# A change to a kernel

A Trainium2 kernel in Tile for eight cores. Each change is traced through the code before it is run; then its result is given, and at the end why.

## The inputs

From the reference program:

~~~python
kernel_name = 'mk_xattn_ffn_d1_seqx_r4_3fc444'
~~~

The reference program's inputs, by name, type and shape, before any split over the cores:

~~~text
x: bfloat16 [128, 128, 256]
ctx_1024: bfloat16 [128, 128, 256]
L0_xattn_Wq: bfloat16 [256, 256]
L0_xattn_Wk: bfloat16 [256, 256]
L0_xattn_Wv: bfloat16 [256, 256]
L0_xattn_lambda_q1: bfloat16 [8]
L0_xattn_lambda_q2: bfloat16 [8]
L0_xattn_lambda_k1: bfloat16 [8]
L0_xattn_lambda_k2: bfloat16 [8]
L0_ffn_gate_w: bfloat16 [16, 256]
L0_ffn_w_gate: bfloat16 [16, 256, 128]
L0_ffn_w_up: bfloat16 [16, 256, 128]
L0_ffn_w_down: bfloat16 [16, 128, 256]
L0_ffn_ws_gate: bfloat16 [256, 128]
L0_ffn_ws_up: bfloat16 [256, 128]
L0_ffn_ws_down: bfloat16 [128, 256]
~~~

## The kernel

This version passes the check below.

~~~python
from collections import deque
import concourse.bass as bass
import concourse.tile as tile
from concourse import mybir
from concourse.replica_groups import CoreAddress, get_dma_mask_from_physical, logical_to_physical_core_id
BF = mybir.dt.bfloat16
F16 = mybir.dt.float16
F32 = mybir.dt.float32
U32 = mybir.dt.uint32
I32 = mybir.dt.int32
ACT = mybir.ActivationFunctionType
ALU = mybir.AluOpType
AX = mybir.AxisListType
P = 128
NB = 16
D = 256
NE = 16
GROUPS = [[2 * g, 2 * g + 1] for g in range(8)]
R_LO = 1e-30
CHUNKS = [list(range(0, 7)), list(range(7, 16))]
def input_shard_spec():
    s = ("core_a", "core_b", "hbm")
    return {"x": (s, None, None), "ctx_1024": (s, None, None)}
def to_rank0(arm):
    phys = logical_to_physical_core_id(arm.logical - arm.logical % 8, arm.pa.node_id)
    a = CoreAddress.from_physical(phys)
    return a.pnc, a.rid, get_dma_mask_from_physical(arm.pa.phys, phys)
def kernel(tc, ins, outs):
    nc = tc.nc
    out = outs[0]
    x_in, ctx_in = ins["x"], ins["ctx_1024"]
    from contextlib import ExitStack
    with ExitStack() as es:
        ET = mybir.EngineType
        es.enter_context(tc.manual_schedule(engines={ET.PE, ET.Activation, ET.DVE, ET.Pool}))
        cp = es.enter_context(tc.tile_pool(name="const", bufs=1))
        pp = es.enter_context(tc.tile_pool(name="persist", bufs=1))
        wk = es.enter_context(tc.tile_pool(name="work", bufs=2))
        es_att = ExitStack()
        dp = es.enter_context(tc.tile_pool(name="dram", bufs=1, space=bass.MemoryType.DRAM))
        ps_sc = es.enter_context(tc.tile_pool(name="ps_sc", bufs=4, space=bass.MemoryType.PSUM))
        ps_av = es.enter_context(tc.tile_pool(name="ps_av", bufs=2, space=bass.MemoryType.PSUM))
        ps_ms = es.enter_context(tc.tile_pool(name="ps_ms", bufs=2, space=bass.MemoryType.PSUM))
        ap_ = es_att.enter_context(tc.tile_pool(name="attn", bufs=1))
        wa = es_att.enter_context(tc.tile_pool(name="wattn", bufs=2))
        def ms(name, dt=F32, parts=P):
            return ps_ms.tile([parts, 512 if dt == F32 else 1024], dt, tag="ms", name=name)
        x_sb = pp.tile([P, NB, D], BF, name="x_sb")
        ctx_sb = ap_.tile([P, NB, D], BF, name="ctx_sb")
        wnat = {nm: ap_.tile([P, 2, D], BF, name="nat" + nm) for nm in ("Wq", "Wk", "Wv")}
        def ldx(gi, qx_, qc_):
            lo, hi = GROUPS[gi][0], GROUPS[gi][-1] + 1
            qx_.dma_start(x_sb[:, lo:hi, :], x_in[lo:hi].rearrange("b t d -> t b d"))
            qc_.dma_start(ctx_sb[:, lo:hi, :], ctx_in[lo:hi].rearrange("b t d -> t b d"))
        def ldw(nm, q):
            q.dma_start(wnat[nm][:], ins["L0_xattn_" + nm][:, :].rearrange("(c p) i -> p c i", p=P))
        ldx(0, nc.sync, nc.scalar)
        ldw("Wq", nc.sync)
        ldw("Wk", nc.scalar)
        ldw("Wv", nc.sync)
        lv = ap_.tile([P, 4, 8], BF, name="lv")
        for i, nm in enumerate(("lambda_q1", "lambda_k1", "lambda_q2", "lambda_k2")):
            nc.scalar.dma_start(lv[:, i, :], ins["L0_xattn_" + nm].rearrange("(o n) -> o n", o=1).to_broadcast([P, 8]))
        ldx(1, nc.sync, nc.sync)
        ldx(2, nc.sync, nc.sync)
        gnat = ap_.tile([NE, D], BF, name="gnat")
        nc.sync.dma_start(gnat[:], ins["L0_ffn_gate_w"][:, :])
        wgu = [cp.tile([P, NE + 1, 2, P], BF, name=f"wgu{z}") for z in range(2)]
        wd = cp.tile([P, NE + 1, D], BF, name="wd")
        wd_warm = wnat["Wq"][:, 0, :]
        ones = cp.tile([P, P], BF, name="ones")
        nc.vector.memset(ones[:], 1.0)
        onesh = cp.tile([P, P], F16, name="onesh")
        nc.vector.memset(onesh[:], 1.0)
        ident = cp.tile([P, P], BF, name="ident")
        nc.gpsimd.affine_select(ident[:], ones[:], pattern=[[1, P]], compare_op=ALU.is_equal, fill=0.0, base=0, channel_multiplier=-1)
        identh = cp.tile([P, P], F16, name="identh")
        nc.gpsimd.affine_select(identh[:], onesh[:], pattern=[[1, P]], compare_op=ALU.is_equal, fill=0.0, base=0, channel_multiplier=-1)
        mh = cp.tile([P, 4], F32, name="mh")
        nc.vector.memset(mh[:], -0.5)
        Va = ap_.tile([P, 8, NE, 17], BF, name="Va")
        nc.vector.memset(Va[:, :, :, 16:17], 1.0)
        Qx = [pp.tile([P, 8, 2, 256], BF, name=f"Qx{i}") for i in range(3)]
        nc.vector.memset(Qx[0][:], 0.0)
        nc.gpsimd.memset(Qx[1][:], 0.0)
        nc.vector.memset(Qx[2][:], 0.0)
        su = cp.tile([P, P], BF, name="su")
        lti = cp.tile([NE, NE], BF, name="lti")
        io = cp.tile([P, NE], F32, name="io")
        iot = cp.tile([NE, 40], F32, name="iot")
        zt = cp.tile([P, D], F16, name="zt")
        jm = cp.tile([P, 8], F32, name="jm")
        WT = {}
        def wtrans(nm):
            wt = cp.tile([P, 2, D], BF, name="T" + nm)
            pt = ms("ptw", BF)
            for kk in range(2):
                for c in range(2):
                    nc.tensor.transpose(pt[:, kk * D + c * P:kk * D + (c + 1) * P], wnat[nm][:, c, kk * P:(kk + 1) * P], ident[:])
            if nm == "Wv":
                nc.vector.tensor_copy(wt[:].rearrange("p k d -> p (k d)"), pt[:, 0:512])
            else:
                nc.scalar.copy(
                    wt[:].rearrange("p k (g i j) -> p (k g) i j", i=8, j=8),
                    pt[:, 0:512].rearrange("p (g j i) -> p g i j", i=8, j=8))
            WT[nm] = wt
        def late_setup():
            nc.vector.memset(zt[:], 0.0)
            nc.gpsimd.affine_select(su[:], ones[:], pattern=[[1, P]], compare_op=ALU.is_gt, fill=0.0, base=0, channel_multiplier=-1)
            yield
            nc.gpsimd.affine_select(lti[:], ones[0:NE, 0:NE], pattern=[[1, NE]], compare_op=ALU.is_ge, fill=0.0, base=0, channel_multiplier=-1)
            nc.gpsimd.iota(io[:], pattern=[[1, NE]], base=0, channel_multiplier=0, allow_small_or_imprecise_dtypes=True)
            nc.gpsimd.iota(iot[:], pattern=[[P, 40]], base=0, channel_multiplier=0, allow_small_or_imprecise_dtypes=True)
            nc.vector.reduce_sum(jm[:], ident[:].rearrange("p (a j) -> p j a", j=8), axis=AX.X)
            yield
        def late_loads():
            hold = lambda ap: nc.gpsimd.memset(ap, 0.0)
            for gi in range(3, len(GROUPS)):
                b0 = GROUPS[gi][0]
                hold(x_sb[0:1, b0, 0:1])
                hold(ctx_sb[0:1, b0, 0:1])
                ldx(gi, nc.sync, nc.sync)
                yield from rest(3)
            for h in range(2):
                for z, nm in ((0, "w_gate"), (1, "w_up")):
                    yield from rest(3)
                    hold(wgu[z][0:1, 8 * h, 0, 0:1])
                    nc.sync.dma_start(wgu[z][:, 8 * h:8 * h + 8, :, :].rearrange("p e c m -> p e (c m)"), ins["L0_ffn_" + nm][8 * h:8 * h + 8].rearrange("e (p c) m -> p e (c m)", c=2))
                yield from rest(3)
                hold(wd[0:1, 8 * h, 0:1])
                nc.sync.dma_start(wd[:, 8 * h:8 * h + 8, :], ins["L0_ffn_w_down"][8 * h:8 * h + 8].rearrange("e m h -> m e h"))
            yield from rest(2)
            for t in (wgu[0][0:1, NE, 0, 0:1], wgu[1][0:1, NE, 0, 0:1], wd[0:1, NE, 0:1]):
                hold(t)
            nc.sync.dma_start(wgu[0][:, NE, :, :].rearrange("p c m -> p (c m)"), ins["L0_ffn_ws_gate"][:, :].rearrange("(p c) m -> p (c m)", c=2))
            nc.sync.dma_start(wgu[1][:, NE, :, :].rearrange("p c m -> p (c m)"), ins["L0_ffn_ws_up"][:, :].rearrange("(p c) m -> p (c m)", c=2))
            nc.sync.dma_start(wd[:, NE, :], ins["L0_ffn_ws_down"][:, :])
            for c2 in range(2):
                for q in range(0, TMs[c2], 8):
                    yield from rest(6)
                    n = min(8, TMs[c2] - q)
                    nc.gpsimd.dma_start(xsd[c2][P * q:P * (q + n), :].rearrange("(p s) d -> p s d", p=P), zt[:].unsqueeze(1).to_broadcast([P, n, D]))
        x1 = pp.tile([P, NB, D], F32, name="x1")
        xn2 = pp.tile([P, NB, D], F16, name="xn2")
        xn2T = pp.tile([P, 2, NB * P], F16, name="xn2T")
        ob = xn2[:].bitcast(BF)
        st1 = pp.tile([P, NB, 6], F32, name="st1")
        mv1 = pp.tile([P, NB, 2], F32, name="mv1")
        ve1 = pp.tile([P, NB], F32, name="ve1")
        nm1 = pp.tile([P, NB], F32, name="nm1")
        nm2 = pp.tile([P, NB], F32, name="nm2")
        rs1 = pp.tile([P, NB], F32, name="rs1")
        st2 = pp.tile([P, NB, 6], F32, name="st2")
        mv2 = pp.tile([P, NB, 2], F32, name="mv2")
        ve2 = pp.tile([P, NB], F32, name="ve2")
        rs2 = pp.tile([P, NB], F32, name="rs2")
        Rall = pp.tile([P, NB, 32], F32, name="Rall")
        lamn = cp.tile([P, 1], F32, name="lamn")
        gwT = cp.tile([P, 2, NE], BF, name="gwT")
        def small_setup():
            lp = ap_.tile([P, 2, 8], F32, name="lp")
            nc.vector.tensor_mul(lp[:, 0, :], lv[:, 0, :], lv[:, 1, :])
            nc.vector.tensor_mul(lp[:, 1, :], lv[:, 2, :], lv[:, 3, :])
            ls = ap_.tile([P, 2], F32, name="ls")
            nc.vector.reduce_sum(ls[:], lp[:], axis=AX.X)
            le = ap_.tile([P, 2], F32, name="le")
            nc.scalar.activation(le[:], ls[:], ACT.Exp)
            nc.vector.tensor_sub(lamn[:], le[:, 1:2], le[:, 0:1])
            nc.vector.tensor_scalar(lamn[:], lamn[:], -0.8, None, ALU.add)
            yield
            pt = ms("ptg", BF)
            for kk in range(2):
                nc.tensor.transpose(pt[:, kk * NE:(kk + 1) * NE], gnat[:].rearrange("p (d two) -> p two d", two=2)[:, kk, :], ident[0:NE, 0:NE])
            nc.vector.tensor_copy(gwT[:], pt[:, 0:2 * NE].rearrange("p (k e) -> p k e", k=2))
            yield
        G = {}
        live = [0]
        done = [-1]
        tail = [False]
        def acq(n=1):
            while live[0] + n > 2:
                yield
            live[0] += n
        def rel(n=1):
            live[0] -= n
        slots = {"t": 4, "c": 4, "g": 1, "sc": 4, "xn": 6, "av": 2}
        def take(k, n=1):
            while slots[k] < n:
                yield
            slots[k] -= n
        def drop():
            if not tail[0]:
                yield
                yield
            live[0] -= 1
            yield
        def rest(n):
            for _ in range(n):
                yield
        xnr = {}
        def ln(gi):
            grp = GROUPS[gi]
            n = len(grp)
            b0 = grp[0]
            gs = slice(b0, b0 + n)
            for b in grp:
                nc.vector.bn_stats(st1[:, b, :], x_sb[:, b, :])
                nc.vector.bn_aggr(mv1[:, b, :], st1[:, b, :])
                yield
            nc.vector.tensor_scalar(ve1[:, gs], mv1[:, gs, 1], 1e-5, None, ALU.add)
            if gi:
                yield from rest(2)
            nc.gpsimd.tensor_tensor(rs1[:, gs], ve1[:, gs], mh[:, 0:n], ALU.pow)
            yield from rest(3 if gi else 1)
            nc.vector.scalar_tensor_tensor(nm1[:, gs], mv1[:, gs, 0], -1.0, rs1[:, gs], ALU.mult, ALU.mult)
            yield from take("xn", 2)
            if gi:
                yield from rest(2)
            xns = []
            for b in grp:
                xn = wa.tile([P, D], F16, bufs=6, name="xn")
                (nc.vector if gi == 0 and b % 2 else nc.gpsimd).tensor_scalar(xn[:], x_sb[:, b, :], rs1[:, b:b + 1], nm1[:, b:b + 1], ALU.mult, ALU.add)
                xns.append(xn)
                yield
            if gi:
                yield from rest(4)
            xnr[gi] = xns
            yield
        def prep(gi):
            grp = GROUPS[gi]
            n = len(grp)
            b0 = grp[0]
            xT = wa.tile([P, 2, n * P], F16, tag="xT", name="xT")
            cT = wa.tile([P, 2, n * P], BF, tag="cT", name="cT")
            for h in range(0, n, 2):
                yield from acq()
                pt = ms("ptc", BF)
                for i in range(2):
                    for kk in range(2):
                        nc.tensor.transpose(pt[:, (kk * 2 + i) * P:(kk * 2 + i + 1) * P], ctx_sb[:, b0 + h + i, kk * P:(kk + 1) * P], ident[:])
                yield
                nc.vector.tensor_copy(cT[:, :, h * P:(h + 2) * P], pt[:, 0:512].rearrange("p (k t) -> p k t", k=2))
                yield from drop()
            while gi not in xnr:
                yield
            xns = xnr.pop(gi)
            for h in range(0, n, 2):
                yield from acq()
                pt = ms("ptx", F16)
                for i in range(2):
                    for kk in range(2):
                        nc.tensor.transpose(pt[:, (kk * 2 + i) * P:(kk * 2 + i + 1) * P], xns[h + i][:, kk * P:(kk + 1) * P], identh[:])
                yield
                nc.vector.tensor_copy(xT[:, :, h * P:(h + 2) * P], pt[:, 0:512].rearrange("p (k t) -> p k t", k=2))
                slots["xn"] += 2
                yield from drop()
            while done[0] < gi - 3:
                yield
            qx = Qx[gi % 3]
            QT = wa.tile([P, 2, n * P], BF, tag="QT", name="QT")
            KT = wa.tile([P, 2, n * P], BF, bufs=3, tag="KT", name="KT")
            for w, src, dst in ((WT["Wq"], xT, QT), (WT["Wk"], cT, KT)):
                yield from acq()
                pq = ms("pq").rearrange("p (c t) -> p c t", c=2)
                for c in range(2):
                    for kk in range(2):
                        nc.tensor.matmul(pq[:, c, 0:n * P], w[:, kk, c * P:(c + 1) * P], src[:, kk, :], start=(kk == 0), stop=(kk == 1))
                yield
                if gi == 0:
                    for c in range(2):
                        nc.vector.tensor_copy(dst[:, c, :], pq[:, c, 0:n * P])
                else:
                    nc.vector.tensor_copy(dst[:], pq[:, :, 0:n * P])
                yield from drop()
                if dst is QT:
                    for j in range(8):
                        (nc.scalar if gi == 0 and j % 2 else nc.sync).dma_start(qx[bass.ds(j, 16, step=8), j, :, :], QT[bass.ds(j, 16, step=8), :, :])
            for h in range(0, n, 2):
                yield from acq()
                pv = ms("pv")
                for i in range(2):
                    for kk in range(2):
                        nc.tensor.matmul(pv[:, i * D:(i + 1) * D], cT[:, kk, (h + i) * P:(h + i + 1) * P], WT["Wv"][:, kk, :], start=(kk == 0), stop=(kk == 1))
                yield
                for i in range(2):
                    nc.scalar.copy(Va[:, (b0 + h + i) % 8, :, 0:16], pv[:, i * D:(i + 1) * D].rearrange("p (h d) -> p h d", d=16))
                yield from drop()
            for bi, b in enumerate(grp):
                G[b] = (qx, KT, bi)
        cur = {}
        def scores(b, c, rr):
            qx, KT, bi = G[b]
            if c == 0 and rr == 0:
                cur[b] = (wa.tile([P, 32, P], BF, name="E"), wa.tile([P, 32, 16], F32, name="A"))
            E = cur[b][0]
            scs = []
            for r in range(2):
                sc = ps_sc.tile([P, 512], F32, tag="sc", name="sc")
                scs.append((r, sc))
                lo = 64 * r
                nc.tensor.matmul(
                    sc[:].rearrange("p (j t) -> p j t", j=4),
                    KT[lo:lo + 64, c, bi * P:(bi + 1) * P],
                    qx[lo:lo + 64, 4 * rr:4 * rr + 4, c, bi * P:(bi + 1) * P],
                    start=True, stop=True)
            for r, sc in scs:
                s0 = c * 16 + r * 8 + rr * 4
                nc.scalar.activation(E[:, s0:s0 + 4, :], sc[:].rearrange("p (j t) -> p j t", t=P), ACT.Exp, scale=0.35355339059327373)
        avt = {}
        def avs(b, c, rr):
            E, A = cur[b]
            va = Va[:, b % 8]
            if rr == 0:
                avt[b, c] = ps_av.tile([P, 512], F32, tag="av", name="av")
            av = avt[b, c][:, 0:272].rearrange("p (s d) -> p s d", d=17)
            for s in [*range(4 * rr, 4 * rr + 4), *range(8 + 4 * rr, 12 + 4 * rr)]:
                nc.tensor.matmul(av[:, s, :], E[:, c * 16 + s, :], va[:, c * 8 + s // 2, :], start=True, stop=True)
            nc.tensor.matmul(avt[b, c][:, 272:512], ident[:], wd_warm[:, 0:240], start=True, stop=True)
        def norm(b, c):
            A = cur[b][1]
            av = avt.pop((b, c))[:, 0:272].rearrange("p (s d) -> p s d", d=17)
            cs = slice(c * 16, c * 16 + 16)
            nc.vector.reciprocal(Rall[:, b, cs], av[:, :, 16])
            nc.vector.tensor_tensor(A[:, cs, :], av[:, :, 0:16], Rall[:, b, cs].unsqueeze(2).to_broadcast([P, 16, 16]), ALU.mult)
        posted = [-1]
        def post(b):
            A = cur.pop(b)[1]
            Av = A[:].rearrange("p (h two) d -> p h two d", two=2)
            yield
            t1 = wa.tile([P, 16, 16], F32, name="t1")
            nc.vector.scalar_tensor_tensor(t1[:], Av[:, :, 1, :], lamn[:, 0:1], Av[:, :, 0, :], ALU.mult, ALU.add)
            yield
            last = b >= NB - 2
            (nc.vector if last else nc.gpsimd).tensor_tensor(x1[:, b, :], t1[:].rearrange("p h d -> p (h d)"), x_sb[:, b, :], ALU.add)
            yield from rest(1 if last else 4)
            nc.vector.bn_stats(st2[:, b, :], x1[:, b, :])
            nc.vector.bn_aggr(mv2[:, b, :], st2[:, b, :])
            nc.vector.tensor_scalar(ve2[:, b:b + 1], mv2[:, b, 1:2], 1e-5, None, ALU.add)
            yield from rest(1 if last else 2)
            nc.gpsimd.tensor_tensor(rs2[:, b:b + 1], ve2[:, b:b + 1], mh[:, 0:1], ALU.pow)
            yield from rest(2 if last else 3)
            nc.vector.scalar_tensor_tensor(nm2[:, b:b + 1], mv2[:, b, 0:1], -1.0, rs2[:, b:b + 1], ALU.mult, ALU.mult)
            yield from rest(1)
            nc.gpsimd.tensor_scalar(xn2[:, b, :], x1[:, b, :], rs2[:, b:b + 1], nm2[:, b:b + 1], ALU.mult, ALU.add)
            yield from rest(2 if last else 4)
            yield from acq()
            pt = ms("pt2", F16)
            for kk in range(2):
                nc.tensor.transpose(pt[:, kk * P:(kk + 1) * P], xn2[:, b, :].rearrange("p (d two) -> p two d", two=2)[:, kk, :], identh[:])
            yield
            nc.vector.tensor_copy(xn2T[:, :, b * P:(b + 1) * P], pt[:, 0:256].rearrange("p (k t) -> p k t", k=2))
            posted[0] = b
            yield from drop()
        def slow_batch(i):
            one = lambda t: t[:, bass.ds(i, 1), :].rearrange("p a d -> p (a d)")
            sw = lambda shape, dt, name: wa.tile(shape, dt, bufs=1, name="slow_" + name)
            xn = sw([P, D], F16, "xn")
            nc.vector.tensor_scalar(xn[:], one(x_sb), rs1[:, bass.ds(i, 1)], nm1[:, bass.ds(i, 1)], ALU.mult, ALU.add)
            xTs, cTs = sw([P, 2, P], F16, "xT"), sw([P, 2, P], BF, "cT")
            for src, dst, dt, idn in ((xn[:], xTs, F16, identh), (one(ctx_sb), cTs, BF, ident)):
                pt = ms("slow_pt", dt)
                for kk in range(2):
                    nc.tensor.transpose(pt[:, kk * P:(kk + 1) * P], src[:, kk * P:(kk + 1) * P], idn[:])
                nc.vector.tensor_copy(dst[:].rearrange("p k t -> p (k t)"), pt[:, 0:256])
            QTs, KTs = sw([P, 2, P], BF, "QT"), sw([P, 2, P], BF, "KT")
            for w, src, dst in ((WT["Wq"], xTs, QTs), (WT["Wk"], cTs, KTs)):
                for c in range(2):
                    pq = ms("slow_pq")
                    for kk in range(2):
                        nc.tensor.matmul(pq[:, 0:P], w[:, kk, c * P:(c + 1) * P], src[:, kk, :], start=(kk == 0), stop=(kk == 1))
                    nc.vector.tensor_copy(dst[:, c, :], pq[:, 0:P])
            pv = ms("slow_pv")
            for kk in range(2):
                nc.tensor.matmul(pv[:, 0:D], cTs[:, kk, :], WT["Wv"][:, kk, :], start=(kk == 0), stop=(kk == 1))
            va = sw([P, NE, 17], BF, "va")
            nc.vector.memset(va[:], 1.0)
            nc.vector.tensor_copy(va[:, :, 0:16], pv[:, 0:D].rearrange("p (h d) -> p h d", d=16))
            A = wk.tile([P, 32, 16], F32, tag="sil", name="slow_A")
            for c in range(2):
                for r in range(4):
                    lo, s0, j0 = 64 * (r // 2), c * 16 + r * 4, 4 * (r % 2)
                    sc = ms("slow_sc")
                    qm = sw([P, 4, P], BF, "qm")
                    for j in range(4):
                        nc.vector.tensor_scalar(qm[:, j], QTs[:, c, :], jm[:, j0 + j:j0 + j + 1], None, ALU.mult)
                    for j in range(4):
                        nc.tensor.matmul(sc[:, j * P:(j + 1) * P], qm[lo:lo + 64, j, :], KTs[lo:lo + 64, c, :], start=True, stop=True)
                    scv = sc[:].rearrange("p (j k) -> p j k", j=4)
                    mx = sw([P, 4], F32, "mx")
                    nc.vector.reduce_max(mx[:], scv, axis=AX.X)
                    df = wk.tile([P, 4, P], F32, tag="sila", bufs=1, name="slow_df")
                    nc.vector.tensor_tensor(df[:], scv, mx[:].unsqueeze(2).to_broadcast([P, 4, P]), ALU.subtract)
                    e = sw([P, 4, P], BF, "e")
                    nc.scalar.activation(e[:], df[:], ACT.Exp, scale=0.35355339059327373)
                    pt = ms("slow_et", BF)
                    for j in range(4):
                        nc.tensor.transpose(pt[:, j * P:(j + 1) * P], e[:, j, :], ident[:])
                    eT = sw([P, 4, P], BF, "eT")
                    nc.vector.tensor_copy(eT[:].rearrange("p j t -> p (j t)"), pt[:, 0:512])
                    av = ms("slow_av")
                    for j in range(4):
                        nc.tensor.matmul(av[:, j * 17:(j + 1) * 17], eT[:, j, :], va[:, (s0 + j) // 2, :], start=True, stop=True)
                    avv = av[:, 0:68].rearrange("p (j d) -> p j d", d=17)
                    rc = sw([P, 4], F32, "rc")
                    nc.vector.reciprocal(rc[:], avv[:, :, 16])
                    nc.vector.tensor_tensor(A[:, s0:s0 + 4, :], avv[:, :, 0:16], rc[:].unsqueeze(2).to_broadcast([P, 4, 16]), ALU.mult)
            Av = A[:].rearrange("p (h two) d -> p h two d", two=2)
            t1 = sw([P, 16, 16], F32, "t1")
            nc.vector.scalar_tensor_tensor(t1[:], Av[:, :, 1, :], lamn[:, 0:1], Av[:, :, 0, :], ALU.mult, ALU.add)
            xr = t1[:].rearrange("p h d -> p (h d)")
            nc.vector.tensor_tensor(xr, xr, one(x_sb), ALU.add)
            nc.vector.tensor_copy(one(x1), xr)
            st, mv, sm = sw([P, 6], F32, "st"), sw([P, 2], F32, "mv"), sw([P, 3], F32, "sm")
            nc.vector.bn_stats(st[:], xr)
            nc.vector.bn_aggr(mv[:], st[:])
            nc.vector.tensor_scalar(sm[:, 0:1], mv[:, 1:2], 1e-5, None, ALU.add)
            nc.gpsimd.tensor_tensor(sm[:, 1:2], sm[:, 0:1], mh[:, 0:1], ALU.pow)
            nc.vector.scalar_tensor_tensor(sm[:, 2:3], mv[:, 0:1], -1.0, sm[:, 1:2], ALU.mult, ALU.mult)
            xn = sw([P, D], F16, "xn2")
            nc.vector.tensor_scalar(xn[:], xr, sm[:, 1:2], sm[:, 2:3], ALU.mult, ALU.add)
            nc.vector.tensor_copy(one(xn2), xn[:])
            pt = ms("slow_p2", F16)
            for kk in range(2):
                nc.tensor.transpose(pt[:, kk * P:(kk + 1) * P], xn[:].rearrange("p (d two) -> p two d", two=2)[:, kk, :], identh[:])
            nc.vector.tensor_copy(xn2T[:, :, bass.ds(i * P, P)], pt[:, 0:256].rearrange("p (k t) -> p k t", k=2))
        def guard(ci):
            bs = CHUNKS[ci]
            b0, nb = bs[0], len(bs)
            while posted[0] < bs[-1]:
                yield
            R = Rall[:, b0:b0 + nb, :].rearrange("p b s -> p (b s)")
            gd = pp.tile([P, 4], F32, name=f"gd{ci}")
            okb = pp.tile([P, 1], BF, name=f"okb{ci}")
            nc.vector.tensor_reduce(gd[:, 0:1], R, axis=AX.X, op=ALU.min)
            nc.vector.tensor_reduce(gd[:, 1:2], R, axis=AX.X, op=ALU.max)
            nc.vector.tensor_scalar(gd[:, 2:3], gd[:, 0:1], R_LO, None, ALU.is_ge)
            nc.vector.tensor_scalar(gd[:, 3:4], gd[:, 1:2], 1e30, None, ALU.is_le)
            nc.vector.tensor_tensor(okb[:], gd[:, 2:3], gd[:, 3:4], ALU.mult)
            yield from slack()
            yield from acq()
            pf = ms("pf")
            nc.tensor.matmul(pf[0:1, 0:1], okb[:], ones[:, 0:1], start=True, stop=True)
            yield
            fl = pp.tile([1, 1], I32, name=f"fl{ci}")
            nc.vector.tensor_scalar(fl[:], pf[0:1, 0:1], 127.5, None, ALU.is_lt)
            rel()
            yield from slack()
            yield from take("g")
            yield from acq(2)
            fv = nc.values_load(fl[0:1, 0:1], engines=[ET.PE, ET.Activation, ET.DVE, ET.Pool, ET.SP], min_val=0, max_val=1, skip_runtime_bounds_check_because="the result of a comparison is 0 or 1")
            with tc.If(fv > 0):
                with tc.For_i(b0, b0 + nb) as i:
                    slow_batch(i)
            rel(2)
            slots["g"] += 1
            guarded.append(ci)
            yield
        guarded = []
        tiled = []
        fin_b = set()
        def slack():
            yield
            if not finish[0]:
                yield
        finish = [False]
        def gate(ci):
            bs = CHUNKS[ci]
            nb = len(bs)
            L = pp.tile([P, nb, NE], F32, name=f"L{ci}")
            M8 = pp.tile([P, nb, 8], F32, name=f"M8{ci}")
            I8 = pp.tile([P, nb, 8], U32, name=f"I8{ci}")
            yield from guard(ci)
            yield from acq()
            pl = ms("pl")
            for i, b in enumerate(bs):
                for kk in range(2):
                    nc.tensor.matmul(pl[:, i * NE:(i + 1) * NE], xn2T[:, kk, b * P:(b + 1) * P], gwT[:, kk, :], start=(kk == 0), stop=(kk == 1))
            yield
            nc.vector.tensor_copy(L[:].rearrange("p b e -> p (b e)"), pl[:, 0:nb * NE])
            rel()
            for i in range(nb):
                nc.vector.max(M8[:, i, :], L[:, i, :])
                if i % 3 == 2:
                    yield
            for i in range(nb):
                nc.vector.max_index(I8[:, i, :], M8[:, i, :], L[:, i, :])
                if i % 3 == 2:
                    yield
            If = pp.tile([P, nb, 2], F32, name=f"If{ci}")
            nc.vector.tensor_copy(If[:], I8[:, :, 0:2])
            m1 = pp.tile([P, nb, NE], BF, name=f"m1{ci}")
            m2 = pp.tile([P, nb, NE], BF, name=f"m2{ci}")
            iob = io[:].unsqueeze(1).to_broadcast([P, nb, NE])
            for m, i in ((m1, 0), (m2, 1)):
                nc.vector.tensor_tensor(m[:], iob, If[:, :, i:i + 1].to_broadcast([P, nb, NE]), ALU.is_equal)
            G["m", ci] = (m1, m2)
            sg = pp.tile([P, nb, 2], F32, name=f"sg{ci}")
            G["w", ci] = sg
            G["M8", ci] = M8
            yield
        def weights(ci):
            sg, M8 = G["w", ci], G["M8", ci]
            nb = len(CHUNKS[ci])
            nc.vector.tensor_scalar(sg[:], M8[:, :, 0:2], -1.0, 80.0, ALU.mult, ALU.min)
            yield
            nc.scalar.activation(sg[:], sg[:], ACT.Exp)
            if ci == 1:
                tail[0] = True
            yield
            nc.vector.tensor_scalar(sg[:], sg[:], 1.0, None, ALU.add)
            nc.vector.reciprocal(sg[:], sg[:])
            sm = pp.tile([P, nb], F32, name=f"sm{ci}")
            nc.vector.tensor_tensor(sm[:], sg[:, :, 0], sg[:, :, 1], ALU.add)
            yield
            nc.vector.tensor_scalar(sm[:], sm[:], 1e-20, None, ALU.add)
            nc.vector.reciprocal(sm[:], sm[:])
            nc.vector.scalar_tensor_tensor(sg[:], sm[:].unsqueeze(2).to_broadcast([P, nb, 2]), 2.5, sg[:], ALU.mult, ALU.mult)
            weighted.append(ci)
            yield
        weighted = []
        def glu(mm, n, h):
            if tail[0]:
                yield from take("sc", 2)
                pg, pu = [ps_sc.tile([P, 512], F32, tag="sc", name=nm) for nm in ("pg", "pu")]
                mm(0, pg)
                mm(1, pu)
                yield
                s = wk.tile([P, 512], BF, tag="sil", name="sil")
                nc.scalar.activation(s[:, 0:n], pg[:, 0:n], ACT.Silu)
                yield
                nc.vector.tensor_tensor(h, s[:, 0:n], pu[:, 0:n], ALU.mult)
                slots["sc"] += 2
            else:
                yield from take("g")
                yield from acq()
                pg = ms("pg")
                mm(0, pg)
                yield
                s = wk.tile([P, 512], F32, tag="sil", name="th")
                nc.scalar.activation(s[:, 0:n], pg[:, 0:n], ACT.Tanh, scale=0.5)
                yield
                a = wk.tile([P, 512], F32, tag="sila", bufs=1, name="sila")
                nc.vector.scalar_tensor_tensor(a[:, 0:n], s[:, 0:n], 1.0, pg[:, 0:n], ALU.add, ALU.mult)
                rel()
                yield
                yield from acq()
                pu = ms("pu")
                mm(1, pu)
                yield
                nc.vector.scalar_tensor_tensor(h, a[:, 0:n], 0.5, pu[:, 0:n], ALU.mult, ALU.mult)
                rel()
                slots["g"] += 1
            yield
        def shared(ci, hsh):
            bs = CHUNKS[ci]
            for i in range(0, len(bs), 4):
                n = min(4, len(bs) - i) * P
                t0 = bs[i] * P
                def mm(z, pz):
                    for kk in range(2):
                        nc.tensor.matmul(pz[:, 0:n], wgu[z][:, NE, kk, :], xn2T[:, kk, t0:t0 + n], start=(kk == 0), stop=(kk == 1))
                yield from glu(mm, n, hsh[:, i * P:i * P + n])
        TMs = [2 * len(c) + 15 for c in CHUNKS[:2]]
        xsd, yd = [], []
        for ci in range(2):
            xsd.append(dp.tile([TMs[ci] * P, D], F16, name=f"xsd{ci}"))
            yd.append(dp.tile([TMs[ci] * P, D], BF, name=f"yd{ci}"))
        def par(gens, width):
            act = []
            gens = deque(gens)
            while gens or act:
                if gens and len(act) < width:
                    act.append(gens.popleft())
                for g in list(act):
                    if next(g, "end") == "end":
                        act.remove(g)
                yield
        evr = {}
        loaded = [False]
        def tiles(ci, t0, n, xs, et, yv):
            yield from take("t")
            yield from acq()
            pt = ms("pxs", F16)
            for i in range(n):
                for kk in range(2):
                    nc.tensor.transpose(pt[:, (kk * 2 + i) * P:(kk * 2 + i + 1) * P], xs[:, t0 % 8 + i, :].rearrange("p (d two) -> p two d", two=2)[:, kk, :], identh[:])
            yield
            xsT = wk.tile([P, 2, 2 * P], F16, bufs=4, name="xsT")
            nc.vector.tensor_copy(xsT[:, :, 0:n * P], pt[:, 0:512].rearrange("p (k t) -> p k t", k=2)[:, :, 0:n * P])
            rel()
            yield
            yield from take("sc")
            g = ps_sc.tile([P, 2, 2 * P], F32, tag="sc", name="pgu")
            q0 = t0 - t0 % 8
            if (ci, q0) not in evr:
                _, evr[ci, q0] = nc.values_load_multi_w_load_instructions(et[0:1, q0:min(q0 + 8, TMs[ci])], engines=[ET.PE], min_val=0, max_val=NE - 1, skip_runtime_bounds_check_because="clamped to 15 by the min above and a count of true comparisons is never negative")
            ev = evr[ci, q0][t0 - q0:t0 - q0 + n]
            for z in range(2):
                for i in range(n):
                    for kk in range(2):
                        nc.tensor.matmul(g[:, z, i * P:(i + 1) * P], wgu[z][:, bass.ds(ev[i], 1), kk, :].rearrange("p a m -> p (a m)"), xsT[:, kk, i * P:(i + 1) * P], start=(kk == 0), stop=(kk == 1))
            yield
            s = wk.tile([P, 512], BF, tag="sil", name="sil")
            nc.scalar.activation(s[:, 0:n * P], g[:, 0, 0:n * P], ACT.Silu)
            yield
            h = wk.tile([P, 2 * P], BF, bufs=4, name="h")
            nc.vector.tensor_tensor(h[:, 0:n * P], s[:, 0:n * P], g[:, 1, 0:n * P], ALU.mult)
            slots["sc"] += 1
            yield
            yield from take("av")
            py = ps_av.tile([P, 512], F32, tag="av", name="py")
            for q in range(n):
                nc.tensor.matmul(py[:, q * D:(q + 1) * D], h[:, q * P:(q + 1) * P], wd[:, bass.ds(ev[q], 1), :].rearrange("p a h -> p (a h)"), start=True, stop=True)
            yield
            Y = wk.tile([P, 2, D], BF, bufs=4, name="Y")
            nc.scalar.copy(Y[:, 0:n, :], py[:, 0:n * D].rearrange("p (s d) -> p s d", d=D))
            slots["av"] += 1
            nc.sync.dma_start(yv[:, t0:t0 + n, :], Y[:, 0:n, :])
            slots["t"] += 1
            yield
        def comb(ci, i, b, slu, hsh):
            sg = G["w", ci]
            while not loaded[0]:
                yield
            if ci == 0:
                yield from rest(2 * i)
            yield from take("c")
            Yg = wk.tile([P, 2, D], BF, bufs=4, name="Yg")
            dg = wk.tile([P, 2, P], BF, bufs=4, name="dg")
            for k in range(2):
                nc.gpsimd.indirect_dma_start(Yg[:, k, :], None, yd[ci][:], bass.IndirectOffsetOnAxis(slu[:, k, i:i + 1], 0))
                nc.vector.tensor_scalar(dg[:, k, :], ident[:], sg[:, i, k:k + 1], None, ALU.mult)
                yield
            yield from rest(8 if ci == 0 else 3)
            yield from acq()
            po = ms("po")
            nc.tensor.matmul(po[:, 0:D], hsh[:, i * P:(i + 1) * P], wd[:, NE, :], start=True, stop=False)
            for k in range(2):
                nc.tensor.matmul(po[:, 0:D], dg[:, k, :], Yg[:, k, :], start=False, stop=(k == 1))
            yield
            nc.vector.tensor_tensor(ob[:, b, :], po[:, 0:D], x1[:, b, :], ALU.add)
            fin_b.add(b)
            slots["c"] += 1
            rel()
            yield
        def sparse(ci):
            bs = CHUNKS[ci]
            nb = len(bs)
            T = 2 * nb + 15
            yield from gate(ci)
            bg.append(weights(ci))
            m1, m2 = G["m", ci]
            M = pp.tile([P, nb, NE], BF, name=f"M{ci}")
            nc.vector.tensor_tensor(M[:], m1[:], m2[:], ALU.add)
            yield from slack()
            yield from acq()
            pc = ms("pc", parts=NE)
            for i in range(nb):
                nc.tensor.matmul(pc[:, 0:P], M[:, i, :], ones[:], start=(i == 0), stop=(i == nb - 1))
            yield
            md = pp.tile([NE, P], I32, name=f"md{ci}")
            nc.vector.tensor_scalar(md[:], pc[:, 0:P], 127.0, None, ALU.add)
            rel()
            nc.vector.tensor_scalar(md[:], md[:], -128, None, ALU.bitwise_and)
            nt = pp.tile([NE, P], BF, name=f"nt{ci}")
            nc.vector.tensor_copy(nt[:], md[:])
            yield from slack()
            yield from acq()
            pr = ms("pr")
            nc.tensor.matmul(pr[:, 0:nb * NE], su[:], M[:].rearrange("p b e -> p (b e)"), start=True, stop=False)
            for i in range(nb - 1):
                nc.tensor.matmul(pr[:, (i + 1) * NE:nb * NE].rearrange("p (b e) -> p b e", e=NE), ones[:], M[:, i:i + 1, :].to_broadcast([P, nb - 1 - i, NE]), start=False, stop=False)
            nc.tensor.matmul(pr[:, 0:nb * NE].rearrange("p (b e) -> p b e", e=NE), nt[:], su[0:NE, 0:NE].unsqueeze(1).to_broadcast([NE, nb, NE]), start=False, stop=True)
            yield
            prv = pr[:, 0:nb * NE].rearrange("p (b e) -> p b e", e=NE)
            sl = pp.tile([P, 2, nb], F32, name=f"sl{ci}")
            tmps = []
            for k, m in enumerate((m1, m2)):
                tmp = wk.tile([P, 9, NE], F32, name="tmp")
                nc.vector.tensor_tensor(tmp[:, 0:nb, :], m[:], prv, ALU.mult)
                tmps.append(tmp)
            rel()
            yield
            yield from acq()
            pcum = ms("pcum", parts=NE)
            nc.tensor.matmul(pcum[:, 0:T], lti[:], nt[:, 0:T], start=True, stop=True)
            yield
            cm = pp.tile([NE, T], BF, name=f"cm{ci}")
            nc.vector.tensor_tensor(cm[:], pcum[:, 0:T], iot[:, 0:T], ALU.is_le)
            rel()
            for k in range(2):
                nc.vector.reduce_sum(sl[:, k, :], tmps[k][:, 0:nb, :], axis=AX.X)
            slu = pp.tile([P, 2, nb], U32, name=f"slu{ci}")
            nc.vector.tensor_copy(slu[:], sl[:])
            yield from slack()
            yield from acq()
            pe = ms("pe")
            nc.tensor.matmul(pe[0:1, 0:T], ones[0:NE, 0:1], cm[:], start=True, stop=True)
            yield
            et = pp.tile([1, T], I32, name=f"et{ci}")
            nc.vector.tensor_scalar(et[:], pe[0:1, 0:T], 15.0, None, ALU.min)
            rel()
            while ci not in weighted:
                yield
            hsh = pp.tile([P, nb * P], BF, name=f"hsh{ci}")
            def scat():
                sct = []
                for i, b in enumerate(bs):
                    for k in range(2):
                        ins_ = nc.gpsimd.indirect_dma_start(xsd[ci][:], bass.IndirectOffsetOnAxis(slu[:, k, i:i + 1], 0), xn2[:, b, :], None)
                        for o in sct:
                            tc.declare_no_dep(getattr(ins_, "ins", ins_), getattr(o, "ins", o), reason="every scatter of a chunk writes slots of its own")
                        sct.append(ins_)
                        yield
                        if not tail[0]:
                            yield
                yield from rest(3 if tail[0] else 6)
            def rest_of():
                yield from shared(ci, hsh)
            yield from par([scat(), rest_of()], 2)
            xv = xsd[ci][0:T * P, :].rearrange("(s p) d -> p s d", p=P)
            xss = []
            for lo in range(0, T, 8):
                hi = min(T, lo + 8)
                if ci == 1 and lo < 16:
                    xs = x_sb[:, lo:lo + 8, :].bitcast(F16)
                else:
                    xs = wk.tile([P, 8, D], F16, bufs=4, tag="xs", name="xs")
                nc.gpsimd.dma_start(xs[:, 0:hi - lo, :], xv[:, lo:hi, :])
                xss.append(xs)
            loaded[0] = ci == 1
            yield from rest(3 if tail[0] else 6)
            while not tail[0]:
                yield
            if ci == 1:
                while 0 not in tiled:
                    yield
            yv = yd[ci][0:T * P, :].rearrange("(s p) d -> p s d", p=P)
            yield from par([tiles(ci, t0, min(2, T - t0), xss[t0 // 8], et, yv) for t0 in range(0, T, 2)], 4)
            tiled.append(ci)
            yield from rest(3 if tail[0] else 6)
            yield from par([comb(ci, i, b, slu, hsh) for i, b in enumerate(bs)], 4 if ci else nb)
        def run(g):
            for _ in g:
                pass
        posts, bg = [], []
        pgens = [prep(gi) for gi in range(1, len(GROUPS))]
        lgens = [ln(gi) for gi in range(1, len(GROUPS))]
        def rnd():
            for g in list(posts):
                if next(g, "end") == "end":
                    posts.remove(g)
            for gs in (lgens, pgens):
                for g in gs[:2]:
                    if next(g, "end") == "end":
                        gs.remove(g)
            for g in list(bg):
                if next(g, "end") == "end":
                    bg.remove(g)
        cur_g = [0]
        rn = [0]
        def dummy(n, src=None):
            for i in range(n):
                nc.tensor.matmul(warm[:, 0:P], ones[:], ones[:], start=True, stop=True)
        warm = ps_av.tile([P, 512], F32, tag="av", name="warm")
        dummy(28)
        l0 = ln(0)
        for _ in range(3):
            next(l0)
        for nm in ("Wq", "Wk", "Wv"):
            wtrans(nm)
        p0 = prep(0)
        for _ in range(3):
            next(p0)
        for _ in l0:
            pass
        for _ in p0:
            dummy(5)
        for _ in range(4):
            next(lgens[0])
        dummy(24)
        prev = prev2 = None
        bg += [late_setup(), small_setup(), late_loads()]
        for gi, grp in enumerate(GROUPS):
            cur_g[0] = gi
            while grp[-1] not in G:
                rnd()
            for b in grp:
                for c in range(2):
                    for rr in range(2):
                        scores(b, c, rr)
                        rnd()
                        if prev is not None:
                            avs(prev[0], prev[1], rr)
                        if rr == 0 and prev2 is not None:
                            norm(*prev2)
                            if prev2[1] == 1:
                                posts.append(post(prev2[0]))
                        rnd()
                    prev, prev2 = (b, c), prev
                for ci, ch in enumerate(CHUNKS[:2]):
                    if b == ch[-1]:
                        bg.append(sparse(ci))
            done[0] = gi
        finish[0] = True
        norm(*prev2)
        for rr in range(2):
            avs(prev[0], prev[1], rr)
        norm(*prev)
        posts.append(post(prev[0]))
        while 1 not in guarded:
            rnd()
        es_att.close()
        fin = es.enter_context(tc.tile_pool(name="fin", bufs=1))
        pid0 = nc.partition_id(engines=[ET.Activation, ET.SP])
        ov = out[:, :, :].rearrange("(r b) t d -> t r b d", r=8)
        pieces = [[(0, 2)], [(2, 2)], [(4, 3)], [(7, 3)], [(10, 2)], [(12, 2)], [(14, 2)]]
        evs = {b0: fin.tile([P, 8, nb, D], BF, name=f"ev{b0}")[:] for b0, nb in ((0, 2), (2, 2), (4, 3), (7, 3), (10, 2))}
        for b0, q in ((12, Qx[0]), (14, Qx[2])):
            evs[b0] = q[:].rearrange("p j c t -> p (j c t)").rearrange("p (r b d) -> p r b d", r=8, b=2)
        def send(k, cc):
            for arm in tc.SwitchCoreId([ET.Pool]):
                pid, rid, mask = to_rank0(arm)
                r = arm.logical % 8
                for b0, nb in pieces[k]:
                    cc.remote_dma(evs[b0][:, r].rearrange("p b d -> p (b d)"), ob[:, b0:b0 + nb, :].rearrange("p b d -> p (b d)"), remote_sem=cc.sems[k], pid=pid, routing_id=rid, dma_engine_mask=mask)
        def recv(k, cc):
            yield from rest(6 if k < 3 else 3)
            for arm in tc.SwitchCoreId([ET.Pool]):
                if arm.logical % 8 == 0:
                    cc.wait_inc(cc.sems[k], len(pieces[k]) * (4 * 16 + 4 * 8), acquire=[evs[b0] for b0, _ in pieces[k]])
            yield from rest(2)
            todo = [(b0, i) for b0, nb in pieces[k] for i in range(nb)]
            while todo:
                now, todo = todo[:1 if k < 3 else 3], todo[1 if k < 3 else 3:]
                with tc.If(pid0 < 1):
                    for b0, i in now:
                        nc.scalar.dma_start(ov[:, :, b0 + i, :], evs[b0][:, :, i, :])
                if todo:
                    yield from rest(2 if k < 3 else 1)
        with tc.collective(replica_groups=[list(range(8))], shared_outs=[*evs.values()], sems=len(pieces)) as cc:
            k = 0
            while posts or bg or k < len(pieces):
                rnd()
                while k < len(pieces) and all(b in fin_b for b0, nb in pieces[k] for b in range(b0, b0 + nb)):
                    send(k, cc)
                    bg.append(recv(k, cc))
                    k += 1
~~~

## The check

Each version is built for the chip and then run in the instruction-level simulator with its race detector on. The run must end, and the outputs must be finite and agree with the reference within bounds. A version can fail by a data race, a semaphore race, a deadlock, NaN or inf, wrong values, a read of memory that it has not written, or a refusal by the build. The simulator fills memory that was never written with NaN and refuses most reads of bytes that still belong to an earlier tile. Tile gives a tile its slot at its first write; tiles of one tag take their slots in the order in which the code first writes them, while other ready work may be reordered; a deadlock over slots is found when the kernel is built. The race detector takes semaphore waits and drains, with what follows from them, as order. Queue order serves between TensorE's matmuls and transposes, except in the row-tile case below; on another engine it does not order a compute instruction's write after an earlier compute instruction's read, whatever the distance. It also counts as data races, when nothing orders them, two engines on one PSUM bank and 32-partition quadrant, reads included; two matmuls from different row tiles of one tiling mode into one bank and quadrant; and two Pool instructions in which different Q7 cores both read or both write the same 16 partitions, the cores being counted from each operand's start partition. A wait on an engine's compute instruction covers its earlier compute instructions. Most reads of SBUF or PSUM bytes last written under another tensor's name are refused, padding included.

## Change 1, to the kernel above

~~~diff
--- before.py
+++ after.py
@@ -17,7 +17,7 @@
 NE = 16
 GROUPS = [[2 * g, 2 * g + 1] for g in range(8)]
 R_LO = 1e-30
-CHUNKS = [list(range(0, 7)), list(range(7, 16))]
+CHUNKS = [list(range(0, 8)), list(range(8, 16))]
 def input_shard_spec():
     s = ("core_a", "core_b", "hbm")
     return {"x": (s, None, None), "ctx_1024": (s, None, None)}
@@ -43,7 +43,10 @@
         ps_ms = es.enter_context(tc.tile_pool(name="ps_ms", bufs=2, space=bass.MemoryType.PSUM))
         ap_ = es_att.enter_context(tc.tile_pool(name="attn", bufs=1))
         wa = es_att.enter_context(tc.tile_pool(name="wattn", bufs=2))
+        early = [True]
         def ms(name, dt=F32, parts=P):
+            if early[0]:
+                return ps_sc.tile([parts, 512 if dt == F32 else 1024], dt, tag="sc", name=name)
             return ps_ms.tile([parts, 512 if dt == F32 else 1024], dt, tag="ms", name=name)
         x_sb = pp.tile([P, NB, D], BF, name="x_sb")
         ctx_sb = ap_.tile([P, NB, D], BF, name="ctx_sb")
@@ -83,7 +86,6 @@
         Qx = [pp.tile([P, 8, 2, 256], BF, name=f"Qx{i}") for i in range(3)]
         nc.vector.memset(Qx[0][:], 0.0)
         nc.gpsimd.memset(Qx[1][:], 0.0)
-        nc.vector.memset(Qx[2][:], 0.0)
         su = cp.tile([P, P], BF, name="su")
         lti = cp.tile([NE, NE], BF, name="lti")
         io = cp.tile([P, NE], F32, name="io")
@@ -158,20 +160,12 @@
         lamn = cp.tile([P, 1], F32, name="lamn")
         gwT = cp.tile([P, 2, NE], BF, name="gwT")
         def small_setup():
-            lp = ap_.tile([P, 2, 8], F32, name="lp")
-            nc.vector.tensor_mul(lp[:, 0, :], lv[:, 0, :], lv[:, 1, :])
-            nc.vector.tensor_mul(lp[:, 1, :], lv[:, 2, :], lv[:, 3, :])
-            ls = ap_.tile([P, 2], F32, name="ls")
-            nc.vector.reduce_sum(ls[:], lp[:], axis=AX.X)
-            le = ap_.tile([P, 2], F32, name="le")
-            nc.scalar.activation(le[:], ls[:], ACT.Exp)
-            nc.vector.tensor_sub(lamn[:], le[:, 1:2], le[:, 0:1])
-            nc.vector.tensor_scalar(lamn[:], lamn[:], -0.8, None, ALU.add)
-            yield
+            yield from acq()
             pt = ms("ptg", BF)
             for kk in range(2):
                 nc.tensor.transpose(pt[:, kk * NE:(kk + 1) * NE], gnat[:].rearrange("p (d two) -> p two d", two=2)[:, kk, :], ident[0:NE, 0:NE])
             nc.vector.tensor_copy(gwT[:], pt[:, 0:2 * NE].rearrange("p (k e) -> p k e", k=2))
+            rel()
             yield
         G = {}
         live = [0]
@@ -769,16 +763,31 @@
             next(l0)
         for nm in ("Wq", "Wk", "Wv"):
             wtrans(nm)
+        lp = ap_.tile([P, 2, 8], F32, name="lp")
+        nc.vector.tensor_mul(lp[:, 0, :], lv[:, 0, :], lv[:, 1, :])
+        nc.vector.tensor_mul(lp[:, 1, :], lv[:, 2, :], lv[:, 3, :])
+        ls = ap_.tile([P, 2], F32, name="ls")
+        nc.vector.reduce_sum(ls[:], lp[:], axis=AX.X)
+        le = ap_.tile([P, 2], F32, name="le")
+        nc.scalar.activation(le[:], ls[:], ACT.Exp)
         p0 = prep(0)
         for _ in range(3):
             next(p0)
         for _ in l0:
             pass
-        for _ in p0:
-            dummy(5)
-        for _ in range(4):
-            next(lgens[0])
-        dummy(24)
+        l1, p1 = lgens.pop(0), pgens.pop(0)
+        for i, _ in enumerate(p0):
+            dummy(2)
+            if i > 2:
+                next(l1, None)
+        nc.vector.tensor_sub(lamn[:], le[:, 1:2], le[:, 0:1])
+        nc.vector.tensor_scalar(lamn[:], lamn[:], -0.8, None, ALU.add)
+        for _ in l1:
+            pass
+        nc.gpsimd.memset(Qx[2][:], 0.0)
+        for _ in p1:
+            dummy(2)
+        early[0] = False
         prev = prev2 = None
         bg += [late_setup(), small_setup(), late_loads()]
         for gi, grp in enumerate(GROUPS):
@@ -814,9 +823,9 @@
         fin = es.enter_context(tc.tile_pool(name="fin", bufs=1))
         pid0 = nc.partition_id(engines=[ET.Activation, ET.SP])
         ov = out[:, :, :].rearrange("(r b) t d -> t r b d", r=8)
-        pieces = [[(0, 2)], [(2, 2)], [(4, 3)], [(7, 3)], [(10, 2)], [(12, 2)], [(14, 2)]]
-        evs = {b0: fin.tile([P, 8, nb, D], BF, name=f"ev{b0}")[:] for b0, nb in ((0, 2), (2, 2), (4, 3), (7, 3), (10, 2))}
-        for b0, q in ((12, Qx[0]), (14, Qx[2])):
+        pieces = [[(0, 3)], [(3, 3)], [(6, 2)], [(8, 3)], [(11, 2)], [(13, 2)], [(15, 1)]]
+        evs = {b0: fin.tile([P, 8, nb, D], BF, name=f"ev{b0}")[:] for b0, nb in ((0, 3), (3, 3), (8, 3), (11, 2), (15, 1))}
+        for b0, q in ((6, Qx[0]), (13, Qx[2])):
             evs[b0] = q[:].rearrange("p j c t -> p (j c t)").rearrange("p (r b d) -> p r b d", r=8, b=2)
         def send(k, cc):
             for arm in tc.SwitchCoreId([ET.Pool]):
~~~

### Trace

1. The diff, in order.
   - `CHUNKS` becomes 0..7 and 8..15, which touches `TMs`, the per-chunk `pp` tiles, `xsd`, `yd`, `xss` and `evr`.
   - `ms` gains an `early` branch into `ps_sc`, tag `sc`.
   - The vector memset of `Qx[2]` is removed.
   - `small_setup` loses the lambda code and gains `acq`/`rel` around `ptg`.
   - The prologue takes the lambda code, runs `ln(1)` and `prep(1)` to their ends (popped from `lgens` and `pgens`), does the `Qx[2]` memset on Pool, and clears `early`.
   - `pieces` and `evs` get new boundaries; `Qx[0]` now holds batches 6–7 and `Qx[2]` holds 13–14.

2. Chunk arithmetic. `TMs = [2 * len(c) + 15 ...]` gives 31 and 31.
   - `iot` has 40 columns, `nt` has 128, and `tmp` holds 9 batches against 8 used.
   - The zero fill runs q = 0, 8, 16, 24 with n = 8, 8, 8, 7, so it covers all 31 slots.
   - `tiles` runs t0 = 0, 2, ..., 30, the last with n = 1; `evr` for q0 = 24 loads `et[0:1, 24:31]`.
   - Tag `xs` (4 buffers) takes four tiles for chunk 0 and two (lo = 16, 24) for chunk 1, since lo = 0, 8 use `x_sb`. `tiled` and `loaded` order their uses.
   - `shared` runs two pieces of 512 columns, which is one bank.
   The indices all fit.

3. Pieces. The batches are 0–2, 3–5, 6–7, 8–10, 11–12, 13–14, 15, which is sixteen without overlap. The `fin` tiles hold 3+3+3+2+1 = 12 batches, as 2+2+3+3+2 did, so space does not grow. `Qx[0]` is last read by the scores of group 6 and `Qx[2]` by group 5. Both are issued before the collective opens, and both are in `shared_outs`. The count in `wait_inc` depends on the number of entries in a piece, still one each. No fault shows here.

4. Can early `ms` tiles run out of `sc` slots? `wtrans` copies each tile out at once, and p0 and p1 run one after the other with one `ms` tile open at a time. Four buffers suffice. PSUM stays at 4 + 2 + 2 = 8 banks, the number the Trainium skill gives per partition. At the end of p1 the last `drop` has returned `live` to 0. The later `scores` tiles wait only for copies already issued.

5. `warm` holds one `av` slot until the last `dummy`, now in the p1 loop. Its writes and the transposes are all TensorE instructions, and nothing reads `warm`. The second `av` tile takes that slot after release.

6. Lambda. `lv` is loaded before the products. `le` is written by the Exp and read by `nc.vector.tensor_sub(lamn[:], ...)` after p0. `lamn` is first read in `post`, much later. This closes.

7. `Qx[2]`: the Pool memset is issued before `prep(2)` can issue its DMAs into `Qx[2]`, because `prep(2)` is first stepped in `rnd`. Tile orders the overlapping writes. All of this Pool work starts at partition 0, so each core keeps its own partitions.

8. Prologue loops: can `for _ in l1` or `for _ in p1` spin without end? `take("xn", 2)` finds at least 4 of 6 left. `xnr[1]` is set before p1 starts. `while done[0] < gi - 3` tests -1 < -2, false. Batches 2 and 3 come from the upfront `ldx(1, ...)`. Both loops end.

9. What do the shortened lists do to the first `rnd`? After the pops, `lgens = [ln(2), ln(3), ...]` and `pgens = [prep(2), prep(3), ...]`. Before the change the first two were 1 and 2, both loaded upfront. Upfront loads stop at `ldx(2, nc.sync, nc.sync)`, batches 4 and 5. Batches 6 and 7 are loaded only by `late_loads`, `for gi in range(3, len(GROUPS))`, which sits third in `bg`.

10. The first trip by hand. For gi = 0, `while grp[-1] not in G` is false at once, so `scores(0, 0, 0)` is issued and then `rnd()`. `posts` is empty. `for gs in (lgens, pgens): for g in gs[:2]` steps `ln(2)`: `bn_stats` of batch 4, loaded. It then steps `ln(3)`: `nc.vector.bn_stats(st1[:, b, :], x_sb[:, b, :])` with b = 6. No DMA into `x_sb[:, 6, :]` has been issued at this point.

11. In the same `rnd`, `prep(2)` takes `live` to 1 and `prep(3)` takes it to 2. So `prep(3)` issues transposes of `ctx_sb[:, 6, ...]` and `ctx_sb[:, 7, ...]`, again before any load of those batches. Only then does the `bg` loop reach `late_loads`, which does `hold(x_sb[0:1, 6, 0:1])` and `ldx(3, ...)`.

12. Could Tile order the read after the load? Dependencies come from the order in which accesses are written. The read comes first, so the DMA becomes a write after a read and is held behind the `bn_stats`. DVE and PE are also under `manual_schedule`, so their order stands. There is no race; the read returns bytes nobody wrote. `x_sb` has no memset before these reads, and its only earlier writes cover batches 0–5; `ctx_sb` likewise.

13. Consequence if execution went on: `mv1[:, 6]`, `rs1`, `nm1` and `cT` for group 3 would carry the NaN fill into `Va` and the scores. Nothing overwrites them with good values, since `ln(3)` computes its statistics once.

14. Weighing. The new chunks, pieces, early PSUM tag and lambda move hold up. The advanced generator lists make group 3 read `x_sb` and `ctx_sb` before their loads are issued, on every schedule. The forecast is a read of never-written memory, with NaN as its visible form if the simulator reports the value rather than the read.

Verdict before the run: it reads memory that it has not written, or goes out of bounds (chance of passing: 4 in 100).

### Result

The version read memory that it had not written, or went out of bounds.

~~~text
concourse.bass_interp.WorkerFailure: Worker process crashed during simulation: 1 (exit code 1), 2 (exit code 1), 3 (exit code 1), 4 (exit code 1), 5 (exit code 1), 6 (exit code 1), 7 (exit code 1), 8 (exit code 1)
Worker 1 raised RuntimeError: Attempt to read data for sbuf tensor x_sb_122 (id: 6) accessed memory that's uninitialized
(The other workers' errors are in this exception's `raised`, and on stderr.)
~~~

## Trying a fix

Steps 10 and 11 found this fault. The message's `x_sb_122` is `x_sb`, and step 10's `bn_stats` of batch 6 is the likely read. Moving `ldx(3, ...)` upfront supplies batches 6 and 7 in both `x_sb` and `ctx_sb`, and keeps the advanced generators.

~~~diff
--- before.py
+++ after.py
@@ -67,4 +67,5 @@
         ldx(1, nc.sync, nc.sync)
         ldx(2, nc.sync, nc.sync)
+        ldx(3, nc.sync, nc.sync)
         gnat = ap_.tile([NE, D], BF, name="gnat")
         nc.sync.dma_start(gnat[:], ins["L0_ffn_gate_w"][:, :])
@@ -118,5 +119,5 @@
         def late_loads():
             hold = lambda ap: nc.gpsimd.memset(ap, 0.0)
-            for gi in range(3, len(GROUPS)):
+            for gi in range(4, len(GROUPS)):
                 b0 = GROUPS[gi][0]
                 hold(x_sb[0:1, b0, 0:1])
~~~

Both tensors' batches 6 and 7 are loaded before the first `rnd`. Groups 4 to 7 are loaded in rounds 1, 4, 7 and 10, before `ln(2)` ends and lets `ln(4)` start. `prep(3)` still waits for `done[0]` before reusing `Qx[0]` and the `KT` slot. No tile is added, so space is unchanged. The remaining risk is a fault hidden behind the first, in the new chunks, the early PSUM tiles or the pieces; their counts appear to hold. Chance of passing: 80 in 100.

The patched version passed the check.

The pass confirms that issuing `ldx(3, ...)` before the loop cures the fault, for `x_sb` and `ctx_sb` together; the version was not run on a chip. It adds no wait beyond the one for the load and keeps every part of change 1. Given up is the late, paced load of group 3 with its two `hold` writes. The two hunks were tested only together. Groups 4 to 7 need no such move.

## Why change 1 failed

Tile takes dependencies in code order, so a load protects only the reads written after it. `rnd` steps `gs[:2]`. Before the change that window started at groups 1 and 2, both loaded up front, and group 3 entered only after `ln(1)` or `prep(1)` ended, many rounds after its load was issued. A chip would be harmed too: those reads would take whatever SBUF held before the load.

The trace in hindsight. The forecast was right. Steps 9 and 10 decided it, by setting the two-wide window against the last load issued up front; step 12 rightly made the later DMA a write after the read. Step 2 errs in "`tiled` and `loaded` order their uses": `loaded` is tested only in `comb`, which reads `Yg` and `hsh`, not `xs`; `tiled` is what holds back the chunk-1 `tiles`, while slot reuse of `xs` is Tile's. Step 13 is too wide in giving `rs1` and `nm1` of the whole group to the NaN fill: `ln(3)` yields after batch 6, so the `bn_stats` of batch 7 is issued a round later, after `ldx(3, ...)`, and only the columns of batch 6 are bad. The result settles the doubt in step 14: the checker reports the read itself, not NaN. The pass of the patched version bears out step 14's view that the chunks, pieces, early PSUM tiles and lambda move hold up under the check.

To carry over. When a change runs the first generators of a windowed list ahead of the loop, recompute which group the window reaches in its first round, and check that this group's loads are already issued.
